# A change to a kernel

A Trainium2 kernel in raw Bass. Each change is traced through the code before it is run; then its result is given, and at the end why.

## The inputs

From the reference program:

~~~python
kernel_name = 'mk_gnn_preln_d2_gnn_r8_b7bef5'
~~~

The reference program's inputs, by name, type and shape:

~~~text
x: float32 [12500, 32]
src: int32 [200000]
dst: int32 [200000]
edge_attr_16: float32 [200000, 16]
L0_gnn_w1a: float32 [48, 96]
L0_gnn_b1a: float32 [96]
L0_gnn_w1b: float32 [96, 96]
L0_gnn_b1b: float32 [96]
L0_gnn_w2a: float32 [128, 48]
L0_gnn_b2a: float32 [48]
L0_gnn_w2b: float32 [48, 32]
L0_gnn_b2b: float32 [32]
~~~

## The kernel

This version passes the check below. Parts that the changes do not touch are left out, as marked.

~~~python
from contextlib import ExitStack
import concourse.bass as bass
from concourse import mybir
FP32 = mybir.dt.float32
BF16 = mybir.dt.bfloat16
FP16 = mybir.dt.float16
FP8 = mybir.dt.float8e3
U8 = mybir.dt.uint8
I32 = mybir.dt.int32
U16 = mybir.dt.uint16
ALU = mybir.AluOpType
ACT = mybir.ActivationFunctionType
AX = mybir.AxisListType
P = 128
N = 12500
E = 200000
DN = 32
DE = 16
DI = DN + DE
DH = 2 * DI
STEPS = 10
ALPHA = 0.1
EPS = 1e-5
J = -(-N // P)
NP = P * J
NL = N - P * (J - 1)
G = 16
T = 1568
# ... lines 29 to 31 left out
BITS = 7
ROUND = 12582912.0
ZB = 7
ZJ = J // ZB
ZW = ZJ * DN
SLOTS = 2
SPLITS = 3
WF = SPLITS * DN
AHEAD_GROUPS = 7
BATCH = 2 * AHEAD_GROUPS
STARTED, HALFWAY = 3, 4
KC = 14
CHUNKS = J // KC
WD = 4
WBITS = 2
WINDOWS = NP // WD
WG = P // WD
PAIRS = WD // 2
WC = PAIRS * J
# ... lines 51 to 62 left out
class Dram:
    def __init__(self, nc):
        dram = lambda name, shape, dt=FP32: nc.dram_tensor(name, shape, dt).ap()
        self.table = dram("row_table", (NP, DN))
        self.attrs = dram("attrs_padded", (EP, DE))
# ... lines 68 to 73 stand in the diff
        sb = lambda name, shape, dt=FP32: ctx.enter_context(nc.sbuf_tensor(f"{name}_{tag}", shape, dt))
        self.banks = ctx.enter_context(nc.psum_tensor(f"banks_{tag}", [P, 8, 512], FP32))
        self.attrs_copied = ctx.enter_context(nc.semaphore(f"attrs_copied_{tag}"))
        self.x = sb("x_nodes", [P, J * DN])
# ... lines 78 to 85 left out
        self.iota = sb("iota_row", [P, P])
        self.iota16 = sb("iota_row16", [P, P], BF16)
        self.ident = sb("identity", [P, P])
        self.zeros = sb("zeros", [P, 512])
        self.zeros16 = sb("zeros16", [P, P], BF16)
# ... lines 91 to 99 left out
        self.src = sb("src_ends", [P, T + AHEAD_GROUPS * G], I32)
        self.dst = sb("dst_ends", [P, T], I32)
# ... lines 102 to 105 left out
class Rows:
    def __init__(self, nc, ctx, tag):
        self.rows = ctx.enter_context(nc.sbuf_tensor(f"rows_{tag}", [P, AHEAD_GROUPS, G, 64], FP32))
        self.gathered = [ctx.enter_context(nc.semaphore(f"gathered{r}_{tag}")) for r in range(AHEAD_GROUPS)]
    def gather(self, pool, b, r, idx, columns):
        for c in columns:
            pool.indirect_dma_start(out=self.rows[:, r, c, 0:DN], out_offset=None, in_=b.dram.table,
                                    in_offset=bass.IndirectOffsetOnAxis(ap=idx[:, c:c + 1], axis=0)).then_inc(self.gathered[r], 16)
# ... lines 114 to 116 left out
class Loads:
    def __init__(self, nc, ctx, tag):
        sem = lambda name: ctx.enter_context(nc.semaphore(f"{name}_{tag}"))
        self.x_in, self.ends_in, self.weights_in = sem("x_in"), sem("ends_in"), sem("weights_in")
def setup(nc, b, edges, ins):
    with ExitStack() as ctx:
        sem = lambda name: ctx.enter_context(nc.semaphore(f"{name}_{b.tag}"))
# ... lines 124 to 131 left out
        def _(sp):
# ... lines 133 to 136 left out
            for tile, ends in ((edges.src[:, 0:T], ins["src"]), (edges.dst, ins["dst"])):
# ... lines 138 to 153 left out
            cut = lambda t: t.rearrange("(a r) d -> a (r d)", a=320)
            sp.dma_start(cut(b.dram.attrs[0:E, :]), cut(ins["edge_attr_16"])).then_inc(b.attrs_copied, 16)
        @block.gpsimd
        def _(pool):
# ... lines 158 to 160 left out
            nc.gpsimd.affine_select(out=b.ident[:, :], in_=b.ident[:, :], compare_op=ALU.not_equal, fill=1.0,
                                    base=0, pattern=[[-1, P]], channel_multiplier=1).then_inc(ident_made, 1)
# ... lines 163 to 185 left out
def begin_loads(nc, b, edges, ins, loads):
    with ExitStack() as ctx:
        sem = lambda name: ctx.enter_context(nc.semaphore(f"{name}_{b.tag}"))
# ... lines 189 to 199 left out
            for tile, ends in ((edges.src[:, 0:T], ins["src"]), (edges.dst, ins["dst"])):
# ... lines 201 to 248 left out
        done = ctx.enter_context(nc.semaphore(f"ln_done_{tag}"))
# ... lines 250 to 290 left out
        sem = lambda name: ctx.enter_context(nc.semaphore(f"{name}_{b.tag}"))
        sb = lambda name, shape, dt=FP32: ctx.enter_context(nc.sbuf_tensor(f"{name}_{b.tag}", shape, dt))
        hot, used, summed, normed, rooted, packed = (sem("hot_made"), sem("hot_used"), sem("deg_summed"), sem("deg_normed"),
                                                     sem("deg_rooted"), sem("ends_packed"))
# ... lines 295 to 300 left out
        ends = ((edges.dst_part, edges.dst_place), (edges.src_part, edges.src_place))[0:sides]
# ... lines 302 to 356 left out
        sem = lambda name: ctx.enter_context(nc.semaphore(f"sorted_{name}_{b.tag}"))
        sb = lambda name, shape, dt=FP32: ctx.enter_context(nc.sbuf_tensor(f"sorted_{name}_{b.tag}", shape, dt))
        counted_off, made, topped, replaced, hot, used, summed, normed, rooted = (
            sem("positions"), sem("made"), sem("topped"), sem("replaced"), sem("hot"), sem("used"), sem("summed"), sem("normed"),
            sem("rooted"))
        stored, split = sem("table_stored"), sem("split")
# ... lines 363 to 365 left out
        node, ends, key = spare[:, 2 * T:3 * T], spare[:, 3 * T:4 * T], sb("key", [P, T])
        top = sb("top", [P, LIST])
        top_i, at_i, local_i = sb("top_int", [P, LIST], I32), sb("end_int", [P, LIST], I32), sb("local_int", [P, LIST], I32)
        at, local = sb("end_at", [P, LIST]), sb("local", [P, LIST])
        id_i, low_i, high_i = sb("id_int", [P, LIST], I32), sb("low_int", [P, LIST], I32), sb("high_int", [P, LIST], I32)
# ... lines 371 to 482 left out
def edge_sums(nc, b, edges, agg_tile, messages, s, tiles, third=None):
    idx, rows, turn, msg, part_hot, spread, w_third = tiles
# ... lines 485 to 491 left out
                pool.sem_inc(s["taken"], 1)
# ... lines 493 to 506 left out
                    sp.sem_inc(s["taken"], 1)
# ... lines 508 to 584 left out
        sem = lambda name: ctx.enter_context(nc.semaphore(f"mlp_{name}_{tag}"))
# ... lines 586 to 685 left out
def general_layers(nc, b, edges, agg_tile):
    with ExitStack() as ctx:
        s = {name: ctx.enter_context(nc.semaphore(f"any_{name}")) for name in GATHER_SEMS}
        counters = [s[name] for name in GATHER_SEMS]
        s["gathered"] = ctx.enter_context(nc.semaphore("any_gathered"))
        sb = lambda name, shape, dt=FP32: ctx.enter_context(nc.sbuf_tensor(f"any_{name}", shape, dt))
        tiles = (sb("idx", [P, G], I32), sb("rows", [P, G, 64]), sb("turn", [P, P]), sb("msg", [P, 2, DN]),
# ... lines 693 to 711 left out
        with nc.Fori(0, STEPS) as step:
            with nc.Block() as block:
# ... lines 714 to 718 left out
                def _(sp):
                    sp.wait_ge(s["scaled"], 1)
                    sp.dma_start(b.dram.table.rearrange("(p j) d -> p (j d)", j=J), spread[:, 0, :]).then_inc(s["stored"], 16)
# ... lines 722 to 730 left out
def combine(nc, dve, b, scaled):
    nc.vector.tensor_tensor(per_node(b.f[:, :]), per_node(b.f[:, :]), spread_over(b.dst_norm[:, :]), ALU.mult).then_inc(scaled, 1)
    dve.wait_ge(scaled, 1)
    nc.vector.tensor_scalar(b.f[:, :], b.f[:, :], 1.0 - ALPHA, None, ALU.mult).then_inc(scaled, 1)
    dve.wait_ge(scaled, 2)
# ... lines 736 to 746 stand in the diff
            sp.dma_start(out[0:P * (J - 1), :].rearrange("(j p) d -> p j d", p=P), per_node(b.f[:, :])[:, 0:J - 1, :]).then_inc(stored, 16)
            sp.dma_start(out[P * (J - 1):N, :], b.f[0:NL, (J - 1) * DN:J * DN]).then_inc(stored, 16)
            sp.wait_ge(stored, 32)
def prepare_sorted(nc, b, edges, ins, kept, ahead, spare):
    same, cont, last_row, window_row, unsorted, overfull = kept
    with ExitStack() as ctx:
        sem = lambda name: ctx.enter_context(nc.semaphore(f"{name}_{b.tag}"))
        sb = lambda name, shape, dt=FP32: ctx.enter_context(nc.sbuf_tensor(f"{name}_{b.tag}", shape, dt))
        made, keyed, first_in, summed, counted, moved, tri = (
# ... lines 756 to 763 left out
        column, through = sb("column_count", [P, J]), sb("columns_through", [P, J])
        start, last = sb("node_start", [P, J]), sb("node_last", [P, J])
# ... lines 766 to 769 left out
        def _(pool):
# ... lines 771 to 773 left out
            nc.gpsimd.affine_select(out=below[:, :], in_=below[:, :], compare_op=ALU.is_gt, fill=0.0, base=0,
                                    pattern=[[1, P]], channel_multiplier=-1).then_inc(tri, 1)
# ... lines 776 to 778 left out
            for k in range(SLOTS):
                by_half = first_of[:, k, :].rearrange("p (s r h) -> p s r h", s=SLOTS, h=2)
                nc.gpsimd.affine_select(out=by_half, in_=by_half, compare_op=ALU.not_equal, fill=2.0, base=k * P,
                                        pattern=[[-P, SLOTS], [-WD, WG // 2], [-P // 2, 2]], channel_multiplier=1).then_inc(tri, 1)
            ahead.gather_first(pool, b, edges, range(STARTED, HALFWAY))
        @block.sync
        def _(sp):
            sp.wait_ge(made, 1)
# ... lines 787 to 795 left out
        def _(dve):
            n = [0]
            def step(ins_):
                n[0] += 1
                ins_.then_inc(made, 1)
# ... lines 801 to 858 left out
def messages_and_counts(nc, b, edges, same, window_row, tail, out_int, ahead):
# ... lines 860 to 862 left out
    with ExitStack() as ctx:
        sem = lambda name: ctx.enter_context(nc.semaphore(f"{name}_{b.tag}"))
        sb = lambda name, shape, dt=FP32: ctx.enter_context(nc.sbuf_tensor(f"{name}_{b.tag}", shape, dt))
        rows, gathered = ahead.rows, ahead.gathered
# ... lines 867 to 870 left out
        indexed, taken, passed, turned, turn_read, mixed, mix_read, summed = (
            sem("indexed"), sem("rows_taken"), sem("passed"), sem("pairs_turned"), sem("pairs_read"), sem("mixed"),
            sem("mix_read"), sem("run_summed"))
# ... lines 874 to 878 left out
        idx = sb("idx", [P, AHEAD_GROUPS, G], I32)
# ... lines 880 to 888 left out
        base = sb("window_base", [P, 1])
# ... lines 890 to 1158 left out
def nodes_of_runs(nc, b, edges, agg_tile, cont, last_row, tail, out_int, counted_edges, crowded, parts):
# ... lines 1160 to 1165 left out
    with ExitStack() as ctx:
        sem = lambda name: ctx.enter_context(nc.semaphore(f"run_{name}_{b.tag}"))
        sb = lambda name, shape, dt=FP32: ctx.enter_context(nc.sbuf_tensor(f"run_{name}_{b.tag}", shape, dt))
        fetched = [sem(f"fetched{g}") for g in range(GROUPS)]
        pointed, made, spread_made, carried, carry_kept, w_turned, w_kept, w_folded, folded_kept, placed, placed_kept = (
            sem("pointed"), sem("made"), sem("carry_spread"), sem("carried"), sem("carry_kept"), sem("w_turned"), sem("w_kept"),
            sem("w_folded"), sem("folded_kept"), sem("w_placed"), sem("placed_kept"))
        formed, turned, hidden, hidden_read, out_made, out_turned, out_added = (
            sem("formed"), sem("turned"), sem("hidden"), sem("hidden_read"), sem("out_made"), sem("out_turned"), sem("out_added"))
        idx = sb("last_idx", [P, J], I32)
        got = parts[:, :, :, :].rearrange("p s j w -> p (s j w)").bitcast(FP32).rearrange("p (j d) -> p j d", d=DH)
# ... lines 1177 to 1197 left out
        taken = sem("taken")
# ... lines 1199 to 1209 left out
        def _(dve):
# ... lines 1211 to 1292 left out
            def normalise(k):
# ... lines 1294 to 1314 left out
                for part in range(SPLITS):
                    to = parts[:, 0, at, part * DN:(part + 1) * DN]
# ... lines 1317 to 1331 left out
        def _(act):
# ... lines 1333 to 1346 left out
            def rectify(g):
# ... lines 1348 to 1350 left out
                for half in range(2):
                    nc.scalar.activation(mid[:, g % 2, half, :], ps[:, HIDDEN + 2 * (g % 2) + half, 0:N_COLS], ACT.Relu,
                                         bias=bias[:, half:half + 1]).then_inc(hidden_read, 1)
# ... lines 1354 to 1361 left out
        def _(pe):
            nc.tensor.transpose(ps[0:DH, FOLDED, 0:DH + 1], b.w1b[:, :], b.ident[0:DH + 1, 0:DH + 1]).then_inc(w_turned, 1)
# ... lines 1364 to 1366 left out
            pe.wait_ge(made, 13 + BLOCKS_IN)
            for fb in range(BLOCKS_IN):
                rows, of = (DN, b.w2a_h[:, :]) if fb == H_AT else (DH + 1, w_agg[:, :])
# ... lines 1370 to 1393 left out
            def put_out(g):
# ... lines 1395 to 1397 left out
                for half in range(2):
                    last = nc.tensor.matmul(ps[:, OUT + g % 2, 0:N_COLS], w_out[:, half, :], mid[:, g % 2, half, :],
                                            start=(half == 0), stop=(half == 1))
# ... lines 1401 to 1403 left out
                    hide(g)
                if g:
                    put_out(g - 1)
# ... lines 1407 to 1419 stand in the diff
        chunk_in = [sem(f"chunk_in{k}") for k in range(RING)]
        head_in, head_opened, prepared, opened, unit_used, stacked, passed = (
            sem("head_in"), sem("head_opened"), sem("prop_prepared"), sem("unit_opened"), sem("unit_used"), sem("stack_made"),
            sem("sweep_passed"))
        head_swept, head_drained, head_folded, head_read, head_fresh = (
# ... lines 1425 to 1430 stand in the diff
        drain = sb("drained", [P, 2, (TILES // STRIPS) * P])
        head_drain = sb("head_drained_sums", [P, HEAD * P])
# ... lines 1433 to 1503 stand in the diff
            dve.wait_ge(head_in, 16)
            first_units = units[:, 0:4, :, :, :].rearrange("p u a j c -> p (u a j c)").bitcast(I32)
# ... lines 1506 to 1521 stand in the diff
                steps = [0]
                def step(ins_):
                    steps[0] += 1
# ... lines 1525 to 1531 stand in the diff
                    part = parts[:, 1 - side, where, k * DN:(k + 1) * DN]
                    of, left = (t1, t2) if k % 2 == 0 else (t2, t1)
                    step(nc.vector.tensor_copy(part, of))
# ... lines 1535 to 1560 stand in the diff
            def fold(n, half):
                pe.wait_ge(drained, n + 3)
                pe.wait_ge(folds_read, n + 1)
                pe.sem_inc(passed, 1)
                for a in range(TILES // STRIPS):
                    last = nc.tensor.matmul(b.banks[:, FOLD[half], a * P:(a + 1) * P], drain[:, half, a * P:(a + 1) * P], eye[:, :],
                                            start=True, stop=True)
                last.then_inc(folded, 1)
            def fold_head(t):
                pe.wait_ge(head_drained, t + 2)
                pe.wait_ge(head_read, t + 1)
                pe.sem_inc(passed, 1)
                for a in range(HEAD):
# ... lines 1574 to 1579 stand in the diff
                for v in range(first, last_unit):
# ... lines 1581 to 1588 stand in the diff
                        j = v * UJ + jj
                        for k in range(SPLITS):
# ... lines 1591 to 1597 stand in the diff
            def sweep_head(t, side):
                pe.wait_ge(head_drained, t + 1)
                pe.sem_inc(passed, 1)
                for j in range(J):
                    for k in range(SPLITS):
                        term = j * SPLITS + k
                        at = DN * (term % STRIPS)
                        last = nc.tensor.matmul(b.banks[at:at + DN, HEAD_SWEEP, 0:HEAD * P], parts[:, side, j, k * DN:(k + 1) * DN],
# ... lines 1606 to 1628 stand in the diff
                            fold_head(t)
            for strip in range(STRIPS):
                nc.tensor.matmul(b.banks[strip * DN:(strip + 1) * DN, SWEEP[0], 0:COLS], b.zeros16[:, 0:DN],
                                 b.zeros16[:, :].unsqueeze(1).broadcast_to([P, COLS // P, P]), start=False, stop=True)
def needs_general(nc, b, counted_edges, crowded, unsorted, flag):
    with nc.semaphore("flag_made") as made, nc.semaphore("flag_turned") as turned, \
            nc.sbuf_tensor("bad_rows", [P, 4], FP32) as bad, nc.Block() as block:
        @block.vector
        def _(dve):
            nc.vector.tensor_scalar(bad[:, 0:1], crowded[:, :], float(COUNT_LIMIT), None, ALU.is_ge).then_inc(made, 1)
            dve.wait_ge(made, 1)
            nc.vector.tensor_tensor(bad[:, 0:1], bad[:, 0:1], unsorted[:, :], ALU.max).then_inc(made, 1)
            dve.wait_ge(turned, 1)
            nc.vector.tensor_reduce(bad[0:1, 1:2], b.banks[0:1, 0, 0:P], AX.X, ALU.max).then_inc(made, 1)
            nc.vector.tensor_reduce(bad[0:1, 2:3], b.banks[0:1, 1, 0:P], AX.X, ALU.add).then_inc(made, 1)
            dve.wait_ge(made, 4)
            nc.vector.tensor_scalar(bad[0:1, 2:3], bad[0:1, 2:3], float(E), None, ALU.not_equal).then_inc(made, 1)
            dve.wait_ge(made, 5)
            nc.vector.tensor_tensor(bad[0:1, 1:2], bad[0:1, 1:2], bad[0:1, 2:3], ALU.max).then_inc(made, 1)
            dve.wait_ge(made, 6)
            nc.vector.tensor_copy(flag[:, :], bad[0:1, 1:2]).then_inc(made, 1)
            dve.wait_ge(made, 7)
        @block.tensor
        def _(pe):
            pe.wait_ge(made, 2)
            nc.tensor.matmul(b.banks[0:1, 0, 0:P], bad[:, 0:1], b.ident[:, :], start=True, stop=True)
            nc.tensor.matmul(b.banks[0:1, 1, 0:P], counted_edges[:, :], b.ident[:, :], start=True, stop=True).then_inc(turned, 1)
def general_way(nc, ins, out, dram):
    with ExitStack() as ctx:
        b = Kept(nc, ctx, dram, "any")
        edges = Edges(nc, ctx, "any")
        agg_tile = ctx.enter_context(nc.sbuf_tensor("agg_nodes_any", [P, J * (DH + 1)], FP32))
# ... lines 1661 to 1667 stand in the diff
        counted_edges = ctx.enter_context(nc.sbuf_tensor("counted_edges", [P, 1], FP32))
        crowded = ctx.enter_context(nc.sbuf_tensor("most_edges", [P, 1], FP32))
        unsorted = ctx.enter_context(nc.sbuf_tensor("unsorted", [P, 1], FP32))
        overfull = ctx.enter_context(nc.sbuf_tensor("overfull", [P, 1], FP32))
        parts = ctx.enter_context(nc.sbuf_tensor("feature_parts_fast", [P, 2, J, WF], BF16))
        spare = parts[:, :, :, :].rearrange("p s j w -> p (s j w)").bitcast(FP32)
        with ExitStack() as edge_ctx:
# ... lines 1675 to 1677 left out
            window_row = edge_ctx.enter_context(nc.sbuf_tensor("window_row", [SLOTS * WG, J // SLOTS + AHEAD_GROUPS], I32))
            out_int = edge_ctx.enter_context(nc.sbuf_tensor("out_int_fast", [P, 2, WC], I32))
            with ExitStack() as rows_ctx:
                ahead, loads = Rows(nc, rows_ctx, "fast"), Loads(nc, rows_ctx, "fast")
                begin_loads(nc, b, edges, ins, loads)
                layer_norm_relu(nc, b, "in", loads.x_in)
                sorted_degrees(nc, b, edges, ins, overfull, ahead, loads, spare)
                prepare_sorted(nc, b, edges, ins, (same, cont, last_row, window_row, unsorted, overfull), ahead, spare)
# ... lines 1686 to 1694 stand in the diff
        fast_way(nc, ins, out, dram, flag)
        bad = nc.values_load(flag[0:1, 0:1], min_val=0, max_val=1)
        with nc.If(bad > 0):
            nc.all_engine_barrier()
            general_way(nc, ins, out, dram)
INPUTS = ["x", "src", "dst", "edge_attr_16", "L0_gnn_w1a", "L0_gnn_b1a", "L0_gnn_w1b", "L0_gnn_b1b",
# ... lines 1701 to 1706 left out
    arrays, ins = {}, {}
# ... lines 1708 to 1710 left out
        ins[name] = nc.dram_tensor(f"in_{name}", a.shape, mybir.dt.from_np(a.dtype), kind="ExternalInput").ap()
# ... lines 1712 to 1715 left out
~~~

## The check

Each version is built for the chip and then run in the instruction-level simulator with its race detector on. The run must end, and the outputs must be finite and agree with the reference within bounds. A version can fail by a data race, a semaphore race, a deadlock, NaN or inf, wrong values, a read of memory that it has not written, or a refusal by the build. The simulator fills memory that was never written with NaN and refuses most reads of bytes that still belong to an earlier tile.

## Change 1, to the kernel above

~~~diff
--- before.py
+++ after.py
@@ -68,6 +68,8 @@
         self.keys = dram("edge_keys", (EP, 2))
         self.running = dram("running_sums", (P, TD, DH))
         self.counts = dram("edge_counts", (CHUNKS, P, J + SLOTS, KC, P // 2), U8)
+        self.feature_rows = [dram(f"feature_rows{side}", (NP, WF), BF16) for side in range(2)]
+        self.x_saved = dram("x_saved", (P, J * DN))
 class Kept:
     def __init__(self, nc, ctx, dram, tag):
         self.tag, self.dram = tag, dram
@@ -736,11 +738,11 @@
     nc.vector.scalar_tensor_tensor(out=b.f[:, :], in0=b.h[:, :], scalar=ALPHA, in1=b.f[:, :], op0=ALU.mult,
                                    op1=ALU.add).then_inc(scaled, 1)
     dve.wait_ge(scaled, 3)
-def store_result(nc, b, out):
+def store_result(nc, b, out, x):
     with nc.semaphore(f"result_added_{b.tag}") as added, nc.semaphore(f"result_stored_{b.tag}") as stored, nc.Block() as block:
         @block.vector
         def _(dve):
-            nc.vector.tensor_tensor(b.f[:, :], b.f[:, :], b.x[:, :], ALU.add).then_inc(added, 1)
+            nc.vector.tensor_tensor(b.f[:, :], b.f[:, :], x, ALU.add).then_inc(added, 1)
         @block.sync
         def _(sp):
             sp.wait_ge(added, 1)
@@ -1407,13 +1409,28 @@
 STRIPS = P // DN
 TILES = 16
 HEAD = J % TILES
-BLOCKS = J // TILES
+BLOCKS = J // TILES - 1
 UJ = 2
 UNITS = KC // UJ
 RING = 2
 NIBBLES = 0x0F0F0F0F
-assert HEAD == 2 and BLOCKS % 2 == 0 and J % KC == 0 and KC % UJ == 0 and (2 * CHUNKS) % RING == 0
-def propagate(nc, b, parts):
+FIRST_GATHERED = HEAD + BLOCKS * TILES
+GATHERS = 256
+GATHERED_EDGES = GATHERS * P
+BANK_TILES = 4
+GBANKS = TILES // BANK_TILES
+GROUP = 4
+GSLOTS = 8
+PE_GROUPS = 2
+PER_TARGET = E // N
+assert HEAD == 2 and J % KC == 0 and KC % UJ == 0 and GATHERS % (GROUP * PE_GROUPS) == 0
+assert J * DN * 4 <= GATHERS // 2 * P and 4 * GATHERS <= J * DN
+def window_of(c):
+    centre = (N - P * FIRST_GATHERED) - ((GATHERS - c) * P - P // 2) // PER_TARGET
+    return min(max(centre - P // 2, 0), TILES * P - P)
+def x_back(hots):
+    return hots[:, 0:J * DN * 4 // P, :].rearrange("p c t -> p (c t)").bitcast(FP32)
+def propagate(nc, b, ins, parts, hots, unsorted):
     with ExitStack() as ctx:
         sem = lambda name: ctx.enter_context(nc.semaphore(f"{name}_{b.tag}"))
         sb = lambda name, shape, dt=FP32: ctx.enter_context(nc.sbuf_tensor(f"{name}_{b.tag}", shape, dt))
@@ -1425,6 +1442,14 @@
             sem("head_swept"), sem("head_drained"), sem("head_folded"), sem("head_fold_read"), sem("head_parts_fresh"))
         drained, folded, folds_read, fresh, chain = (sem("block_drained"), sem("block_folded"),
                                                             sem("folds_read"), sem("parts_fresh"), sem("fresh_chain"))
+        ends_in, x_kept, windows_made, ends_made, ends_turned, idx_made, hots_made, x_returned = (
+            sem("last_ends_in"), sem("x_kept"), sem("windows_made"), sem("ends_made"), sem("ends_turned"), sem("gather_idx_made"),
+            sem("hots_made"), sem("x_returned"))
+        rows_in = [sem(f"feature_rows_in{k}") for k in range(GSLOTS)]
+        table_stored = [sem(f"table_stored{k}") for k in range(2)]
+        group_used, bank_drained, bank_folded, bank_read, bank_fresh = (
+            sem("gather_group_used"), sem("gather_bank_drained"), sem("gather_bank_folded"), sem("gather_bank_read"),
+            sem("gather_bank_fresh"))
         head = sb("head_counts", [P, CHUNKS, HEAD, KC, P], U8)
         packed = sb("packed_ring", [P, RING, TILES, KC, P // 2], U8)
         units = sb("count_units", [P, UNITS, TILES, UJ, P], U8)
@@ -1433,71 +1458,183 @@
         stack, eye = sb("stacked_identities", [P, DN]), sb("unit_identity", [P, P])
         gain = sb("target_gain", [P, J])
         scaled, rest = sb("scaled", [P, TILES * DN]), sb("rest", [P, TILES * DN])
+        row_cols, idx_at, drain_at = GSLOTS * GROUP * WF // 2, GSLOTS * GROUP * WF // 2, GSLOTS * GROUP * WF // 2 + GATHERS
+        rows = b.x[:, 0:row_cols].bitcast(BF16).rearrange("p (s g w) -> p s g w", s=GSLOTS, g=GROUP)
+        idx = b.x[:, idx_at:idx_at + GATHERS].bitcast(I32)
+        bank_drain = b.x[:, drain_at:drain_at + 2 * BANK_TILES * P].rearrange("p (k c) -> p k c", k=2)
+        scratch = lambda at, cols: b.f[:, at * GATHERS:at * GATHERS + cols]
+        src_i, dst_i = scratch(0, GATHERS).bitcast(I32), scratch(1, GATHERS).bitcast(I32)
+        low_i, high_i = scratch(2, GATHERS).bitcast(I32), scratch(3, GATHERS).bitcast(I32)
+        part_f, place_f, row_f, dst_f, local_f = (scratch(at, GATHERS) for at in range(4, 9))
+        local16 = scratch(9, GATHERS // 2).bitcast(BF16)
+        first_i, first_f, off = scratch(10, 2).bitcast(I32), b.f[:, 10 * GATHERS + 2:10 * GATHERS + 4], b.f[:, 10 * GATHERS + 4:10 * GATHERS + 8]
         block = ctx.enter_context(nc.Block())
-        SWEEP, FOLD, HEAD_SWEEP, HEAD_FOLD = (0, 1), (2, 3), 4, 5
+        SWEEP, FOLD, HEAD_SWEEP, HEAD_FOLD, GATHER_BANK = (0, 1), (2, 3), 4, 5, (6, 7)
+        BANK_FOLD_AT = P
         COLS = (TILES // STRIPS) * P
-        steps2, pairs = STEPS // 2, BLOCKS // 2
-        PAIR_CHUNKS = 2 * CHUNKS
+        BANK_COLS = BANK_TILES * P
+        steps2 = STEPS // 2
         CHAIN = 2 + 2 * SPLITS
-        FEATS = BLOCKS + 1
+        FEATS = BLOCKS + 1 + GBANKS
+        STORES = FEATS
         BLOCK_UNITS = CHUNKS * UNITS
         STEP_CHUNKS, STEP_UNITS = BLOCKS * CHUNKS, BLOCKS * BLOCK_UNITS
+        STEP_GROUPS = GATHERS // GROUP
         AHEAD = 2
         HEAD_AFTER = 2
         TERMS = J * SPLITS
+        LEAD = UNITS + 1
+        FOLD_BEHIND = 3
+        assert STEP_CHUNKS * 2 % RING == 0
+        last_of_bank = [max(c for c in range(GATHERS) if window_of(c) < (k + 1) * BANK_COLS) for k in range(GBANKS)]
+        first_of_bank = [min(c for c in range(GATHERS) if window_of(c) + P > k * BANK_COLS) for k in range(GBANKS)]
+        per_visit = GROUP * PE_GROUPS
+        visit_unit = lambda visit: (230 + 73 * visit - (54 if visit >= 18 else 0)) // 10
+        bank_visit = [last_of_bank[k] // per_visit for k in range(GBANKS)]
+        fold_unit = [visit_unit(v) + FOLD_BEHIND for v in bank_visit[:-1]]
+        feature_unit = [u + LEAD for u in fold_unit]
+        half_of = lambda side, m: (side * BLOCKS + m) % 2
         @block.sync
         def _(sp):
-            def load(at, c, k):
-                slot = c % RING
+            def load(slot, k, m):
+                at = SLOTS + HEAD + m * TILES
                 sp.dma_start(packed[:, slot, :, :, :].rearrange("p a j c -> p (a j c)"),
-                             b.dram.counts[k, :, at, :, :].rearrange("p a j c -> p (a j c)")).then_inc(chunk_in[slot], 16)
+                             b.dram.counts[k, :, at:at + TILES, :, :].rearrange("p a j c -> p (a j c)")).then_inc(chunk_in[slot], 16)
             first_units = units[:, 0:4, :, :, :].rearrange("p u a j c -> p (u a j c)")
             sp.dma_start(first_units[:, 0:CHUNKS * HEAD * KC * P // 2].rearrange("p (k c) -> p k c", k=CHUNKS),
                          b.dram.counts[:, :, SLOTS:SLOTS + HEAD, :, :].rearrange("k p a j c -> p k (a j c)")).then_inc(head_in, 16)
-            with sp.Fori(0, STEPS) as t:
-                with sp.Fori(0, pairs) as mm:
-                    for c in range(PAIR_CHUNKS):
-                        half, k = divmod(c, CHUNKS)
-                        sp.wait_ge(opened, (t * pairs + mm) * (PAIR_CHUNKS * UNITS) + (c + 1) * UNITS)
-                        sp.sem_inc(passed, 1)
-                        load(bass.ds(mm * (2 * TILES) + (SLOTS + HEAD + half * TILES), TILES), c, k)
+            with sp.Fori(0, steps2) as tt:
+                for g in range(2 * STEP_CHUNKS):
+                    m, k = divmod(g % STEP_CHUNKS, CHUNKS)
+                    sp.wait_ge(opened, tt * (2 * STEP_UNITS) + (g + 1) * UNITS)
+                    sp.sem_inc(passed, 1)
+                    load(g % RING, k, m)
             for c in range(RING):
-                sp.wait_ge(opened, STEPS * pairs * PAIR_CHUNKS * UNITS + (c + 1) * UNITS)
-                load(slice(SLOTS + HEAD, SLOTS + HEAD + TILES), c, c)
+                sp.wait_ge(opened, STEPS * STEP_UNITS + (c + 1) * UNITS)
+                load(c, c, 0)
+            sp.wait_ge(group_used, GSLOTS + (STEPS - 1) * STEP_GROUPS + (J * DN * 4 // P) // GROUP + 1)
+            sp.dma_start(x_back(hots), b.dram.x_saved).then_inc(x_returned, 16)
             for slot in range(RING):
-                sp.wait_ge(chunk_in[slot], (STEPS * pairs * (PAIR_CHUNKS // RING) + 1) * 16)
+                sp.wait_ge(chunk_in[slot], (STEPS * STEP_CHUNKS // RING + 1) * 16)
+            sp.wait_ge(x_returned, 16)
+            sp.wait_ge(table_stored[0], 16 + STEPS // 2 * STORES * 16)
+            sp.wait_ge(table_stored[1], STEPS // 2 * STORES * 16)
         @block.gpsimd
         def _(pool):
+            nc.gpsimd.iota(first_i[:, :], pattern=[[P * P // PER_TARGET, 2]], base=N - P * FIRST_GATHERED - P // 2 - (GATHERS * P - P // 2) // PER_TARGET,
+                           channel_multiplier=P // PER_TARGET).then_inc(windows_made, 1)
             nc.gpsimd.memset(stack[:, :], 0.0).then_inc(stacked, 1)
             for k in range(STRIPS):
                 pool.wait_ge(stacked, k + 1)
                 nc.gpsimd.affine_select(out=stack[:, :], in_=stack[:, :], compare_op=ALU.not_equal, fill=UNIT,
                                         base=-k * DN, pattern=[[-1, DN]], channel_multiplier=1).then_inc(stacked, 1)
+            pool.wait_ge(idx_made, 1)
+            with pool.Fori(0, steps2) as tt:
+                for side in range(2):
+                    t = tt * 2 + side
+                    pool.wait_ge(table_stored[side], tt * (STORES * 16) + (STORES * 16 if side else 16))
+                    pool.sem_inc(passed, 1)
+                    for g in range(STEP_GROUPS):
+                        pool.wait_ge(group_used, t * STEP_GROUPS + (g + 1))
+                        pool.sem_inc(passed, 1)
+                        for i in range(GROUP):
+                            c = g * GROUP + i
+                            pool.indirect_dma_start(out=rows[:, g % GSLOTS, i, :], out_offset=None, in_=b.dram.feature_rows[side],
+                                                    in_offset=bass.IndirectOffsetOnAxis(ap=idx[:, c:c + 1], axis=0)).then_inc(rows_in[g % GSLOTS], 16)
         @block.scalar
         def _(act):
+            def keep_rows(side, where):
+                act.dma_start(b.dram.feature_rows[side].rearrange("(p j) w -> p j w", j=J)[:, where, :].rearrange("p j w -> p (j w)"),
+                              parts[:, side, where, :].rearrange("p j w -> p (j w)")).then_inc(table_stored[side], 16)
+            def drain_block(t, side, m):
+                n = t * BLOCKS + m
+                act.wait_ge(unit_used, n * BLOCK_UNITS + (BLOCK_UNITS + UNITS))
+                act.wait_ge(folded, n + 1)
+                nc.scalar.copy(drain[:, half_of(side, m), :], b.banks[:, SWEEP[half_of(side, m)], 0:COLS]).then_inc(drained, 1)
             def drain_head(t):
                 act.wait_ge(head_swept, t + 1)
                 act.wait_ge(head_folded, t + 1)
                 nc.scalar.copy(head_drain[:, :], b.banks[:, HEAD_SWEEP, 0:HEAD * P]).then_inc(head_drained, 1)
+            def drain_bank(t, k):
+                act.wait_ge(group_used, t * STEP_GROUPS + (GSLOTS + (bank_visit[k] + 1) * PE_GROUPS))
+                act.wait_ge(bank_folded, t * GBANKS + (k + 1))
+                nc.scalar.copy(bank_drain[0:WF, k % 2, :], b.banks[0:WF, GATHER_BANK[k % 2], 0:BANK_COLS]).then_inc(bank_drained, 1)
+            def keep_block(t, side, m):
+                act.wait_ge(fresh, t * BLOCKS + (m + BLOCKS + 1))
+                act.sem_inc(passed, 1)
+                keep_rows(1 - side, slice(HEAD + m * TILES, HEAD + (m + 1) * TILES))
+            def keep_head(t, side):
+                act.wait_ge(head_fresh, t + 2)
+                act.sem_inc(passed, 1)
+                keep_rows(1 - side, slice(0, HEAD))
+            def keep_bank(t, side, k):
+                act.wait_ge(bank_fresh, t * GBANKS + (k + GBANKS + 1))
+                act.sem_inc(passed, 1)
+                at = FIRST_GATHERED + k * BANK_TILES
+                keep_rows(1 - side, slice(at, at + BANK_TILES))
+            for ends, to in ((ins["src"], src_i), (ins["dst"], dst_i)):
+                act.dma_start(to.rearrange("p (h e) -> p h e", h=2), ends[E - GATHERED_EDGES:E].rearrange("(h c e) -> c h e", h=2, e=P)).then_inc(ends_in, 16)
+            act.dma_start(b.dram.x_saved, b.x[:, :]).then_inc(x_kept, 16)
+            keep_rows(0, slice(0, J))
             act.sem_inc(drained, 2)
             act.sem_inc(head_drained, 1)
-            with act.Fori(0, STEPS) as t:
-                for m in range(BLOCKS):
-                    n = t * BLOCKS + m
-                    act.wait_ge(unit_used, n * BLOCK_UNITS + (BLOCK_UNITS + UNITS))
-                    act.wait_ge(folded, n + 1)
-                    nc.scalar.copy(drain[:, m % 2, :], b.banks[:, SWEEP[m % 2], 0:COLS]).then_inc(drained, 1)
-                    if m == HEAD_AFTER:
-                        drain_head(t)
+            act.sem_inc(bank_drained, 2)
+            with act.Fori(0, steps2) as tt:
+                for side in range(2):
+                    t = tt * 2 + side
+                    drain_block(t, side, 0)
+                    keep_block(t, side, 0)
+                    drain_bank(t, 0)
+                    drain_block(t, side, 1)
+                    keep_bank(t, side, 0)
+                    keep_block(t, side, 1)
+                    drain_block(t, side, 2)
+                    drain_bank(t, 1)
+                    drain_head(t)
+                    keep_block(t, side, 2)
+                    keep_bank(t, side, 1)
+                    drain_block(t, side, 3)
+                    drain_bank(t, 2)
+                    keep_block(t, side, 3)
+                    keep_head(t, side)
+                    keep_bank(t, side, 2)
+                    drain_bank(t, 3)
+                    drain_block(t, side, 4)
+                    keep_bank(t, side, 3)
+                    keep_block(t, side, 4)
         @block.vector
         def _(dve):
+            made = [0]
+            def make(ins_):
+                made[0] += 1
+                ins_.then_inc(ends_made, 1)
+                dve.wait_ge(ends_made, made[0])
             nc.vector.tensor_scalar(gain[:, :], b.dst_norm[:, :], 1.0 - ALPHA, None, ALU.mult).then_inc(prepared, 1)
             nc.vector.tensor_scalar(eye[:, :], b.ident[:, :], UNIT, None, ALU.mult).then_inc(prepared, 1)
             dve.sem_inc(folds_read, 2)
             dve.sem_inc(head_read, 1)
             dve.sem_inc(head_fresh, 1)
+            dve.sem_inc(bank_read, 2)
+            dve.sem_inc(bank_fresh, GBANKS)
             dve.sem_inc(fresh, BLOCKS)
             dve.sem_inc(opened, RING * UNITS)
+            dve.wait_ge(windows_made, 1)
+            make(nc.vector.tensor_copy(first_f[:, :], first_i[:, :]))
+            make(nc.vector.tensor_scalar(first_f[:, :], first_f[:, :], 0.0, float(TILES * P - P), ALU.max, ALU.min))
+            make(nc.vector.tensor_scalar(first_f[:, :], first_f[:, :], float(P * FIRST_GATHERED), None, ALU.add))
+            dve.wait_ge(ends_in, 32)
+            make(nc.vector.tensor_scalar(low_i, src_i, P - 1, None, ALU.bitwise_and))
+            make(nc.vector.tensor_scalar(high_i, src_i, BITS, None, ALU.logical_shift_right))
+            make(nc.vector.tensor_copy(part_f, low_i))
+            make(nc.vector.tensor_copy(place_f, high_i))
+            make(nc.vector.scalar_tensor_tensor(out=row_f, in0=part_f, scalar=float(J), in1=place_f, op0=ALU.mult, op1=ALU.add))
+            make(nc.vector.tensor_copy(dst_f, dst_i))
+            for h in range(2):
+                make(nc.vector.tensor_scalar(local_f[:, h * P:(h + 1) * P], dst_f[:, h * P:(h + 1) * P], first_f[:, h:h + 1], None, ALU.subtract))
+            dve.wait_ge(ends_turned, 1)
+            dve.wait_ge(x_kept, 16)
+            nc.vector.tensor_copy(idx, b.banks[:, GATHER_BANK[0], 0:GATHERS]).then_inc(idx_made, 1)
+            make(nc.vector.tensor_copy(local16, b.banks[:, GATHER_BANK[0], GATHERS:2 * GATHERS]))
             def open_nibbles(to, of):
                 nc.vector.tensor_scalar(to[..., 0:P // 8], of, NIBBLES, None, ALU.bitwise_and)
                 return nc.vector.tensor_scalar(to[..., P // 8:P // 4], of, 4, NIBBLES, ALU.logical_shift_right, ALU.bitwise_and)
@@ -1506,16 +1643,15 @@
             open_nibbles(head[:, :, :, :, :].rearrange("p k a j c -> p (k a j) c").bitcast(I32),
                          first_units[:, 0:CHUNKS * HEAD * KC * P // 8].rearrange("p (r c) -> p r c", c=P // 8)).then_inc(head_opened, 1)
             dve.wait_ge(head_opened, 1)
-            def open_units(t, m, first, last):
-                for v in range(first, last):
-                    c, u = m * CHUNKS + v // UNITS, v % UNITS
-                    if u == 0:
-                        dve.wait_ge(chunk_in[c % RING], (t * (STEP_CHUNKS // RING) + (c // RING + 1)) * 16)
-                    dve.wait_ge(unit_used, t * STEP_UNITS + (c * UNITS + u + 1))
-                    open_nibbles(units[:, u, :, :, :].bitcast(I32),
-                                 packed[:, c % RING, :, u * UJ:(u + 1) * UJ, :].bitcast(I32)).then_inc(opened, 1)
-            def new_features(q, side, got, of_head, at, tiles):
-                where = at if isinstance(at, slice) else bass.ds(at, tiles)
+            def open_unit(tt, side, v):
+                c, u = v // UNITS, v % UNITS
+                if u == 0:
+                    dve.wait_ge(chunk_in[(side * STEP_CHUNKS + c) % RING], tt * (2 * STEP_CHUNKS // RING * 16) + ((side * STEP_CHUNKS + c) // RING + 1) * 16)
+                dve.wait_ge(unit_used, tt * (2 * STEP_UNITS) + (side * STEP_UNITS + v + 1))
+                open_nibbles(units[:, u, :, :, :].bitcast(I32),
+                             packed[:, (side * STEP_CHUNKS + c) % RING, :, u * UJ:(u + 1) * UJ, :].bitcast(I32)).then_inc(opened, 1)
+            def new_features(q, side, got, taken, done, where):
+                tiles = where.stop - where.start
                 t1, t2 = per_node(scaled[:, 0:tiles * DN]), per_node(rest[:, 0:tiles * DN])
                 f, h = per_node(b.f[:, :])[:, where, :], per_node(b.h[:, :])[:, where, :]
                 spread = lambda column: column[:, where].unsqueeze(2).broadcast_to([P, tiles, DN])
@@ -1525,7 +1661,7 @@
                     ins_.then_inc(chain, 1)
                     dve.wait_ge(chain, q * CHAIN + steps[0])
                 step(nc.vector.tensor_tensor(t1, per_node(got), spread(gain), ALU.mult))
-                dve.sem_inc(head_read if of_head else folds_read, 1)
+                dve.sem_inc(taken, 1)
                 step(nc.vector.scalar_tensor_tensor(out=f, in0=h, scalar=ALPHA, in1=t1, op0=ALU.mult, op1=ALU.add))
                 step(nc.vector.tensor_tensor(t1, f, spread(b.src_norm), ALU.mult))
                 for k in range(SPLITS):
@@ -1535,26 +1671,60 @@
                     if k < SPLITS - 1:
                         step(nc.vector.tensor_tensor(left, of, part, ALU.subtract))
                 assert steps[0] == CHAIN
-                dve.sem_inc(head_fresh if of_head else fresh, 1)
+                dve.sem_inc(done, 1)
+            def block_features(t, q, side, m):
+                dve.wait_ge(folded, t * BLOCKS + (m + 3))
+                new_features(q, side, b.banks[:, FOLD[half_of(side, m)], 0:TILES * DN], folds_read, fresh,
+                             slice(HEAD + m * TILES, HEAD + (m + 1) * TILES))
+            def head_features(t, q, side):
+                dve.wait_ge(head_folded, t + 2)
+                new_features(q, side, b.banks[:, HEAD_FOLD, 0:HEAD * DN], head_read, head_fresh, slice(0, HEAD))
+            def bank_features(t, q, side, k):
+                dve.wait_ge(bank_folded, t * GBANKS + (k + 3))
+                at, to = BANK_FOLD_AT + (k % 2) * BANK_TILES * DN, FIRST_GATHERED + k * BANK_TILES
+                new_features(q, side, b.banks[:, HEAD_FOLD, at:at + BANK_TILES * DN], bank_read, bank_fresh, slice(to, to + BANK_TILES))
             early = UNITS + AHEAD
-            open_units(0, 0, 0, early)
+            for v in range(UNITS):
+                open_unit(0, 0, v)
+            PIECE = 32
+            for c in range(0, GATHERS, PIECE):
+                nc.vector.tensor_tensor(hots[:, c:c + PIECE, :], b.iota16[:, :].unsqueeze(1).broadcast_to([P, PIECE, P]),
+                                        local16[:, c:c + PIECE].unsqueeze(2).broadcast_to([P, PIECE, P]), ALU.is_equal).then_inc(hots_made, 1)
+            bad = lambda at: off[:, at:at + 1]
+            make(nc.vector.tensor_scalar(part_f, local_f, float(P), None, ALU.is_ge))
+            make(nc.vector.tensor_reduce(bad(0), part_f, AX.X, ALU.max))
+            make(nc.vector.tensor_scalar(part_f, local_f, 0.0, None, ALU.is_lt))
+            make(nc.vector.tensor_scalar(place_f, dst_f, float(P * FIRST_GATHERED), None, ALU.is_ge))
+            make(nc.vector.tensor_tensor(part_f, part_f, place_f, ALU.mult))
+            make(nc.vector.tensor_reduce(bad(1), part_f, AX.X, ALU.max))
+            make(nc.vector.tensor_tensor(bad(0), bad(0), bad(1), ALU.max))
+            make(nc.vector.tensor_tensor(bad(0)[0:1, :], bad(0)[0:1, :], place_f[0:1, 0:1], ALU.max))
+            make(nc.vector.tensor_tensor(unsorted[:, :], unsorted[:, :], bad(0), ALU.max))
+            for v in range(UNITS, early):
+                open_unit(0, 0, v)
+            dve.wait_ge(hots_made, GATHERS // PIECE)
             with dve.Fori(0, steps2) as tt:
                 for side in range(2):
                     t = tt * 2 + side
                     q = t * FEATS
                     for m in range(BLOCKS):
-                        open_units(t, m, early, BLOCK_UNITS)
-                        if m < BLOCKS - 1:
-                            open_units(t, m + 1, 0, early)
-                        else:
-                            open_units(t + 1, 0, 0, early)
-                        dve.wait_ge(folded, t * BLOCKS + (m + 3))
-                        new_features(q, side, b.banks[:, FOLD[m % 2], 0:TILES * DN], False,
-                                     slice(HEAD + m * TILES, HEAD + (m + 1) * TILES), TILES)
+                        for v in range(m * BLOCK_UNITS + early, (m + 1) * BLOCK_UNITS + early):
+                            if v < STEP_UNITS:
+                                open_unit(tt, side, v)
+                            elif side == 0:
+                                open_unit(tt, 1, v - STEP_UNITS)
+                            else:
+                                open_unit(tt + 1, 0, v - STEP_UNITS)
+                            if v in feature_unit:
+                                bank_features(t, q, side, feature_unit.index(v))
+                                q = q + 1
+                        if m == BLOCKS - 1:
+                            bank_features(t, q, side, GBANKS - 1)
+                            q = q + 1
+                        block_features(t, q, side, m)
                         q = q + 1
                         if m == HEAD_AFTER + 1:
-                            dve.wait_ge(head_folded, t + 2)
-                            new_features(q, side, b.banks[:, HEAD_FOLD, 0:HEAD * DN], True, slice(0, HEAD), HEAD)
+                            head_features(t, q, side)
                             q = q + 1
         @block.tensor
         def _(pe):
@@ -1574,6 +1744,37 @@
                     last = nc.tensor.matmul(b.banks[:, HEAD_FOLD, a * DN:(a + 1) * DN], head_drain[:, a * P:(a + 1) * P], stack[:, :],
                                             start=True, stop=True)
                 last.then_inc(head_folded, 1)
+            def fold_bank(t, k):
+                pe.wait_ge(bank_drained, t * GBANKS + (k + 3))
+                pe.wait_ge(bank_read, t * GBANKS + (k + 1))
+                pe.sem_inc(passed, 1)
+                for a in range(BANK_TILES):
+                    at = BANK_FOLD_AT + (k % 2) * BANK_TILES * DN + a * DN
+                    last = nc.tensor.matmul(b.banks[:, HEAD_FOLD, at:at + DN], bank_drain[0:WF, k % 2, a * P:(a + 1) * P], stack[0:WF, :],
+                                            start=True, stop=True)
+                last.then_inc(bank_folded, 1)
+            def gathered_sums(t, visit):
+                for g in range(visit * PE_GROUPS, (visit + 1) * PE_GROUPS):
+                    pe.wait_ge(rows_in[g % GSLOTS], t * (STEP_GROUPS // GSLOTS * GROUP * 16) + (g // GSLOTS + 1) * (GROUP * 16))
+                    pe.sem_inc(passed, 1)
+                    for i in range(GROUP):
+                        c = g * GROUP + i
+                        if c in first_of_bank:
+                            k = first_of_bank.index(c)
+                            pe.wait_ge(bank_drained, t * GBANKS + (k + 1))
+                            pe.sem_inc(passed, 1)
+                            nc.tensor.matmul(b.banks[0:WF, GATHER_BANK[k % 2], 0:BANK_COLS], b.zeros16[:, 0:WF],
+                                             b.zeros16[:, :].unsqueeze(1).broadcast_to([P, BANK_TILES, P]), start=True, stop=False,
+                                             skip_group_check=True)
+                        w = window_of(c)
+                        cut = min(w + P, (w // BANK_COLS + 1) * BANK_COLS)
+                        for lo, hi in ((w, cut), (cut, w + P)):
+                            if lo < hi:
+                                k = lo // BANK_COLS
+                                last = nc.tensor.matmul(b.banks[0:WF, GATHER_BANK[k % 2], lo - k * BANK_COLS:hi - k * BANK_COLS],
+                                                        rows[:, g % GSLOTS, i, :], hots[:, c, lo - w:hi - w].bitcast(FP8),
+                                                        start=False, stop=False, skip_group_check=True)
+                    last.then_inc(group_used, 1)
             def sweep_units(t, m, side, first, last_unit):
                 if first == 0:
                     pe.wait_ge(drained, t * BLOCKS + (m + 1))
@@ -1581,8 +1782,11 @@
                     u = v % UNITS
                     if m == 0 and v == 0:
                         pe.wait_ge(head_fresh, t + 1)
-                    if m == 0 and v % (TILES // UJ) == HEAD // UJ:
-                        pe.wait_ge(fresh, t * BLOCKS + (v // (TILES // UJ) + 1))
+                    source_block, source_unit = divmod(v - HEAD // UJ, TILES // UJ)
+                    if m == 0 and source_unit == 0 and source_block < BLOCKS:
+                        pe.wait_ge(fresh, t * BLOCKS + (source_block + 1))
+                    if m == 0 and source_block == BLOCKS and source_unit % (BANK_TILES // UJ) == 0:
+                        pe.wait_ge(bank_fresh, t * GBANKS + (source_unit // (BANK_TILES // UJ) + 1))
                     pe.wait_ge(opened, t * STEP_UNITS + (RING * UNITS + m * BLOCK_UNITS + v + 1))
                     pe.sem_inc(passed, 1)
                     for jj in range(UJ):
@@ -1591,7 +1795,7 @@
                             for strip in range(STRIPS):
                                 at = strip * DN
                                 of_strip = units[:, u, :, jj, :].rearrange("p (a s) c -> p s a c", s=STRIPS)[:, strip, :, :]
-                                last = nc.tensor.matmul(b.banks[at:at + DN, SWEEP[m % 2], 0:COLS],
+                                last = nc.tensor.matmul(b.banks[at:at + DN, SWEEP[half_of(side, m)], 0:COLS],
                                                         parts[:, side, j, k * DN:(k + 1) * DN], of_strip.bitcast(FP8),
                                                         start=(j == 0 and k == 0), stop=(j == J - 1 and k == SPLITS - 1))
                     last.then_inc(unit_used, 1)
@@ -1606,23 +1810,42 @@
                                                 head[:, j // KC, :, j % KC, :].bitcast(FP8), start=(term < STRIPS),
                                                 stop=(term >= TERMS - STRIPS))
                 last.then_inc(head_swept, 1)
+            def sweep_and_gather(t, m, side, first, last_unit):
+                for v in range(first, last_unit):
+                    sweep_units(t, m, side, v, v + 1)
+                    at = m * BLOCK_UNITS + v
+                    for visit in range(GATHERS // per_visit):
+                        if visit_unit(visit) == at:
+                            gathered_sums(t, visit)
+                    if at in fold_unit:
+                        fold_bank(t, fold_unit.index(at))
+            pe.wait_ge(ends_made, 3 + 8)
+            for of, what in enumerate((row_f, local_f)):
+                for h in range(2):
+                    at = of * GATHERS + h * P
+                    last = nc.tensor.transpose(b.banks[:, GATHER_BANK[0], at:at + P], what[:, h * P:(h + 1) * P], b.ident[:, :])
+            last.then_inc(ends_turned, 1)
             pe.wait_ge(stacked, STRIPS + 1)
             pe.wait_ge(head_opened, 1)
             pe.sem_inc(unit_used, UNITS)
             pe.sem_inc(folded, 2)
             pe.sem_inc(head_folded, 1)
+            pe.sem_inc(bank_folded, 2)
+            pe.sem_inc(group_used, GSLOTS)
             pe.wait_ge(prepared, 2)
             sweep_units(0, 0, 0, 0, AHEAD)
+            pe.wait_ge(hots_made, GATHERS // 32)
             with nc.Fori(0, steps2, engines=[pe.engine], hint_back_edge=True) as tt:
                 for side in range(2):
                     t = tt * 2 + side
                     for m in range(BLOCKS):
-                        sweep_units(t, m, side, AHEAD, BLOCK_UNITS)
+                        sweep_and_gather(t, m, side, AHEAD, BLOCK_UNITS)
                         if m < BLOCKS - 1:
-                            sweep_units(t, m + 1, side, 0, AHEAD)
+                            sweep_and_gather(t, m + 1, side, 0, AHEAD)
                         else:
                             sweep_units(t + 1, 0, 1 - side, 0, AHEAD)
-                        fold(t * BLOCKS + m, m % 2)
+                            fold_bank(t, GBANKS - 1)
+                        fold(t * BLOCKS + m, half_of(side, m))
                         if m == HEAD_AFTER:
                             sweep_head(t, side)
                         if m == HEAD_AFTER + 1:
@@ -1661,7 +1884,7 @@
         setup(nc, b, edges, ins)
         degrees(nc, b, edges, 2)
         general_layers(nc, b, edges, agg_tile)
-        store_result(nc, b, out)
+        store_result(nc, b, out, b.x[:, :])
 def fast_way(nc, ins, out, dram, flag):
     with ExitStack() as ctx:
         b = Kept(nc, ctx, dram, "fast")
@@ -1686,9 +1909,10 @@
                 messages_and_counts(nc, b, edges, same, window_row, tail, out_int, ahead)
             agg_tile = sb("agg_nodes_fast", [P, J * (DH + 1)])
             nodes_of_runs(nc, b, edges, agg_tile, cont, last_row, tail, out_int, counted_edges, crowded, parts)
-        propagate(nc, b, parts)
+        hots = ctx.enter_context(nc.sbuf_tensor("gathered_hots", [P, GATHERS, P], U8))
+        propagate(nc, b, ins, parts, hots, unsorted)
         needs_general(nc, b, counted_edges, crowded, unsorted, flag)
-        store_result(nc, b, out)
+        store_result(nc, b, out, x_back(hots))
 def program(nc, ins, out):
     dram = Dram(nc)
     with nc.sbuf_tensor("general_flag", [1, 1], I32) as flag:
~~~

### Trace

1. The diff in order.
   - `Dram` gains `feature_rows[0..1]` (NP x 96 bf16) and `x_saved`.
   - `store_result` takes `x` as an argument.
   - `BLOCKS` becomes 5, `FIRST_GATHERED` is 82, and the window constants, `x_back` and `hots` are new.
   - `b.x` is cut into `rows`, `idx` and `bank_drain`. `b.f` is cut into scratch.
   - New semaphores include `rows_in`, `table_stored`, `group_used`, and the `bank_*` set. PSUM banks 6 and 7 are new, and bank 5 gains columns 128 to 383.
   - The SP loop covers two steps. Pool gathers, ACT stores parts and drains banks, DVE builds `hots` and features, and PE gathers and folds.
   - The callers pass `hots` and `unsorted`.

2. Windows. `window_of(c)` is 8c-104, clamped to 0..1920. The iota gives -104 + 8p + 1024h, the same number for c = p + 128h, and DVE clamps it alike. The end loads put edge e of column 128h+p at `[p, 128h+e]`. The transposes then give `[e, c]`, filling bank 6 columns 0..511. Source row = (src & 127)*98 + (src >> 7), which is the `(p j)` layout of the stored table. Edges outside a window set `unsorted`. The check on `place_f[0,0]` covers edges before the gathered part. Indexing holds.

3. Is x lost? `rows` takes columns 0..1535, `idx` 1536..1791, `bank_drain` 1792..2815 of 3136. The first overwrite, `idx`, follows `dve.wait_ge(x_kept, 16)`, and Pool follows `idx_made`. The return DMA fills 98 of the 256 columns of `hots` after `group_used` >= 8 + 9*64 + 25, so groups 0..24 (columns 0..99) of the last step are finished. SP waits for `x_returned`. This closes.

4. Scratch in `b.f` ends at column 2568. PE reads `row_f` and `local_f` after `ends_made` 11 (3+6+2). DVE features overwrite `b.f` only after `ends_turned` and eight `hots_made`. They then write all 2+80+16 tiles before `store_result`. No unwritten read appears.

5. Chunk ring. `STEP_CHUNKS` is 35, odd, so slots run on `g` over 70 loads. DVE waits at `tt*560 + (g//2+1)*16`. SP reloads slot 0 for g=2 at `opened` 21: 14 initial plus the seven units of chunk 0. The final value is 176*16 per slot, matching the SP wait. Units in step 0, middle and last agree, with the nine units of lookahead coming from the extra loads.

6. Gather ring. For g=8, Pool needs `group_used` 9: 8 initial plus group 0 completed, so slot 0 is free. PE waits for four full DMAs, 64 per slot use and 512 per step. The Trainium skill's page "DMA: Bandwidth & Descriptors" says only full increments mean all data landed; these waits ask for the sum of all four. `table_stored[0]` is 16 + 160*tt; `[1]` is 160*(tt+1). Ten stores per step supply that. A later store to the same table needs PE past the intervening gathers, so no foreign increment fills the count.

7. Gather banks. First columns are c=0, 62, 126, 190; last are 76, 140, 204, 255. Bank 6 reopens at c=126 after `bank_drained` 3 (2 plus drain 0). At t=1, k=0 needs 5, drain 2 of step 0. Each opening zero matmul covers 96 partitions x 512 columns with `start=True`, so later writes accumulate onto zeros. ACT reads bank 6 only after visit 9 or 25 has finished, and bank 7 only after visit 17 or 31. This holds.

8. Could the order deadlock? Visits 9, 17, 25 fall at units 88, 147, 200, and folds at 91, 150, 203. DVE features come after opening 99, 158, 211. ACT reaches `drain_bank(0)` after DVE's block 0 feature, which follows the opening of unit 57. `drain_block(3)` needs `keep_bank(1)`, supplied by fold 150 and feature 158. `fold_bank(3)` follows units 245 and 246, and DVE can open up to 253. No cycle appears.

9. Bank 5 now serves two users: head fold in columns 0..63, bank folds in 128..383. Is every PE write ordered against every DVE read of it? `fold_bank(1)` at unit 150 needs unit 150 opened, and DVE opens it after finishing `bank_features(0)` at 99. `fold_head` comes after unit 197, later than feature 158. `fold_bank(3)` needs 245 and 246 opened, after feature 211 and the head feature. Those pairs close.

10. The remaining pair is `head_features(t)` against `fold_bank(t, 2)`. DVE opens through unit 3*49+49+9-1 = 204, then runs `block_features` for m=3, then reads `b.banks[:, HEAD_FOLD, 0:64]`. PE has finished `fold(3)` and `fold_head` after unit 197. It runs 198..203, all already permitted by `opened`, and calls `fold_bank(t, 2)` at 203. Does another wait cover it?
    - `bank_drained` >= 4t+5 is ACT's `drain_bank(2)`. ACT's earlier waits cover `keep_bank(1)` and `drain_block(3)`, not the current head feature.
    - `bank_read` >= 4t+3 is met by feature 0.
    - `head_read` is waited on only in the next `fold_head`.
    
    None depends on the current head read. Without the `- (54 if visit >= 18 else 0)`, the fold would fall at 208, where `opened` would imply that read. At 203 it does not.

11. Are disjoint columns enough? The Trainium skill's page "PSUM — Partial Sum Buffer" says that two engines in one bank and quadrant collide even at disjoint columns, and that guarding must be by bank. Both accesses cover all 128 partitions. Timing may separate them, since PE has six units of matmuls while DVE has about eight short instructions, but no semaphore does.

12. Space: `hots` adds 32768 bytes per partition. Part of `Kept` is left out, so a total cannot be formed.

13. Weighing: values, counts and ring order hold. The single fault found is the unordered PE write and DVE read of bank 5, each step. It is certain as a missing order, though a detector that looks only at bytes or at actual overlap would let it through. The forecast is a data race on that bank, with real doubt.

Verdict before the run: it fails with a data race (chance of passing: 48 in 100).

### Result

The version failed with a data race.

~~~text
PsumBankConflict: PSUM bank conflict (core 0): PE WRITE(banks_fast) and the earlier DVE READ(banks_fast) both use PSUM bank 5, partitions 0-31, and nothing orders them: the earlier instruction is DVE instruction #6675 and engine PE is only synchronized with DVE instructions through #6664.
Prior Instruction I-16113 : DVE TensorTensor wait:S[head_folded_fast]>=R[DVE_tmp_16110] out=[dt.float32@scaled_fast_set:[[512, 128], [1, 64]]] in=[dt.float32@banks_fast_set+2560:[[4096, 128], [1, 64]], dt.float32@target_gain_fast_set:[[98, 128], [1, 2], [0, 32]]] op=AluOpType.mult  update:S[fresh_chain_fast]++1
Current Instruction I-24762 :  PE Matmult out=[dt.float32@banks_fast_set+2688:[[4096, 128], [1, 32]]] in=[dt.float32@stacked_identities_fast_set:[[32, 96], [1, 32]], dt.float32@x_nodes_fast_set+1792:[[3136, 96], [1, 128]]] start_tensor_calc=True stop_tensor_calc=True tile_size=(128, 128) tile_position=(0, 0) 
~~~

## Trying a fix

Step 10 found this: the DVE read at `banks_fast` 2560 (bank 5, 64 columns) is `head_features`; PE's write at 2688 is `fold_bank(t, 2)`. PE must wait for that step's `head_read` there; waiting keeps the visit schedule.

~~~diff
--- before.py
+++ after.py
@@ -1748,4 +1748,6 @@
                 pe.wait_ge(bank_drained, t * GBANKS + (k + 3))
                 pe.wait_ge(bank_read, t * GBANKS + (k + 1))
+                if k == 2:
+                    pe.wait_ge(head_read, t + 2)
                 pe.sem_inc(passed, 1)
                 for a in range(BANK_TILES):
~~~

`head_read` starts at 1 and `head_features(t)` raises it to t+2 after its bank 5 read, so the fold at unit 203 now follows that read. A deadlock is the new risk, but `fold_head(t)` precedes the wait and DVE needs only unit 197 used to open through 204. The other bank 5 pairs are ordered through `opened`. A later hidden fault or wrong values remain possible, though less likely. Chance of passing: 83 in 100.

The patched version passed the check.

The pass confirms that this wait orders the reported pair and that the added wait does not deadlock; the patched version was not run on a chip. It cures the fault. It gives up letting the third bank fold run beside DVE's block 3 features; the rest of the head features, after the bank 5 read, may still run beside it. Raising `FOLD_BEHIND` to 5 would be another place by the code (not run): the fold would follow the opening of unit 205, which comes after the head read.

## Why change 1 failed

The rule that decides the case is in the message (one bank, nothing orders the two accesses) and in the Trainium skill's page "PSUM — Partial Sum Buffer": two engines on one bank and quadrant collide even at disjoint columns. Before the change `propagate` used bank 5 only for the head, and `head_read` in `fold_head` guarded its next write. The new bank folds did not wait on it; `opened` orders the others after the head's read, but not the third, at unit 203. A chip whose timing overlapped the two accesses would be harmed (not run).

The trace in hindsight. The verdict before the run was right, though held with doubt. Step 10 decided it, by comparing unit 203 with DVE's last opening, 204; step 11 supplied the bank rule. Step 2 said too much in "Edges outside a window set `unsorted`": an edge whose target is before node 10496 lies below every window, and the new tests do not flag it, because `place_f` is 0 there; its target belongs to the head or a block, so this is no fault. The result settles step 13's doubt: the detector compares banks and ordering, and reports the pair despite disjoint columns. Step 12 could form no total because of left-out lines; the run got past the build, so space was no obstacle. The patched version passed with that one wait added, so the check found no second fault behind the first.

To carry over. When a new user is put into unused columns of a PSUM bank, check each access by one engine against each access by another to any column of that bank in the same 32-partition quadrant, reads against reads included, and find the wait that orders the two. An order inherited from a run-ahead counter such as `opened` must be recounted at the exact unit where the write falls.
